# A change to a kernel

A Trainium2 kernel in raw Bass. Each change is traced through the code before it is run; then its result is given, and at the end why.

## The inputs

The reference program's inputs, by name, type and shape:

~~~text
x: float32 [8, 128, 256]
ctx_2048: float32 [8, 128, 256]
mask_Bx1x2048_bf1: bool [8, 1, 256]
mask_BxS2_ik0: int32 [8, 128]
mask_BxS2_bf1: bool [8, 128]
L0_xattn_Wq: float32 [128, 128]
L0_xattn_bq: float32 [128]
L0_xattn_Wk: float32 [128, 128]
L0_xattn_bk: float32 [128]
L0_xattn_Wv: float32 [128, 128]
L0_xattn_bv: float32 [128]
L1_xattn_q_w: float32 [256, 256]
L1_xattn_q_b: float32 [256]
L1_xattn_kv_w: float32 [256, 512]
L1_xattn_kv_b: float32 [512]
L1_xattn_out_w: float32 [256, 256]
L1_xattn_out_b: float32 [256]
L1_xattn_postnorm_w: float32 [256]
L1_xattn_mlp_w1: float32 [256, 1024]
L1_xattn_mlp_b1: float32 [1024]
L1_xattn_mlp_w2: float32 [1024, 256]
L1_xattn_mlp_b2: float32 [256]
L2_xattn_ln1_scale: float32 [256]
L2_xattn_ln1_offset: float32 [256]
L2_xattn_wq1: float32 [256, 2048]
L2_xattn_bq1: float32 [2048]
L2_xattn_wk1: float32 [256, 2048]
L2_xattn_bk1: float32 [2048]
L2_xattn_wv1: float32 [256, 2048]
L2_xattn_bv1: float32 [2048]
L2_xattn_wo1: float32 [2048, 256]
L2_xattn_bo1: float32 [256]
L2_xattn_bias_k1: float32 [1, 1, 16, 128]
L2_xattn_bias_v1: float32 [1, 1, 16, 128]
L2_xattn_ln2_scale: float32 [256]
L2_xattn_ln2_offset: float32 [256]
L2_xattn_wq2: float32 [256, 2048]
L2_xattn_bq2: float32 [2048]
L2_xattn_wk2: float32 [256, 2048]
L2_xattn_bk2: float32 [2048]
L2_xattn_wv2: float32 [256, 2048]
L2_xattn_bv2: float32 [2048]
L2_xattn_wo2: float32 [2048, 256]
L2_xattn_bo2: float32 [256]
L2_xattn_bias_k2: float32 [1, 1, 16, 128]
L2_xattn_bias_v2: float32 [1, 1, 16, 128]
L2_xattn_ln_mlp_scale: float32 [256]
L2_xattn_ln_mlp_offset: float32 [256]
L2_xattn_w_fc1: float32 [256, 1024]
L2_xattn_b_fc1: float32 [1024]
L2_xattn_w_fc2: float32 [1024, 256]
L2_xattn_b_fc2: float32 [256]
L3_xattn_ln1_w: float32 [256]
L3_xattn_ln1_b: float32 [256]
L3_xattn_q_w: float32 [256, 256]
L3_xattn_q_b: float32 [256]
L3_xattn_k_w: float32 [256, 256]
L3_xattn_k_b: float32 [256]
L3_xattn_v_w: float32 [256, 256]
L3_xattn_v_b: float32 [256]
L3_xattn_cproj_w: float32 [256, 256]
L3_xattn_cproj_b: float32 [256]
L3_xattn_ln2_w: float32 [256]
L3_xattn_ln2_b: float32 [256]
L3_xattn_fc_w: float32 [256, 1024]
L3_xattn_fc_b: float32 [1024]
L3_xattn_proj_w: float32 [1024, 256]
L3_xattn_proj_b: float32 [256]
~~~

## The kernel

This version passes the check below. Parts that the changes do not touch are left out, as marked.

~~~python
from contextlib import ExitStack
import numpy as np
import concourse.bass as bass
from concourse import mybir
F32 = mybir.dt.float32
F32R = mybir.dt.float32r
U8 = mybir.dt.uint8
I32 = mybir.dt.int32
ACT = mybir.ActivationFunctionType
ALU = mybir.AluOpType
AX = mybir.AxisListType
P = 128
B = 8
D = 256
KT = D // P
H = 16
DK2 = 128
PAIRS = H // 2
FF = 4 * D
FT = FF // P
GT = FT + 2
PACK = 1024
MASKED = -float(2 ** 100)
Q0_SCALE = 8 ** -0.5
Q2_SCALE = DK2 ** -0.5
PACKS = ["L0w0"]
for _n in (["L0sel", "L1att", "L1sel", "L1w1_", "L1w2_", "L3sel"] + [f"L2p{i}_" for i in range(2 * PAIRS)]
           + ["L2w1_", "L2w2_", "L3att", "L3w1_", "L3w2_"]):
    PACKS += [_n + "0", _n + "1"]
STORED_AT = {n: i for i, n in enumerate(PACKS)}
PACKS = [n for n in PACKS if not n.startswith(("L3sel", "L0w"))]
PACK_AT = {n: i for i, n in enumerate(PACKS)}
PARTS = 4
HI_AT = {}
# ... lines 35 to 37 left out
COLS = {}
# ... lines 39 to 43 left out
NCOLS = sum(w for _, w in COLS.values())
ROWS = ["L0v", "L1v", "L1o", "L1b2", "L2bo1", "L2bo2", "L2b2", "L3v", "L3o", "L3b2"]
ROW_SET = 5
ATT = {
    "L1": dict(iters=4, keys=256, units=2, key_tiles=2, stack_a=2, stack_d=1),
    "L3": dict(iters=4, keys=128, units=1, key_tiles=1, stack_a=2, stack_d=1),
}
STEPS = 4
AFFINE = {"L1r": ("L1w", None), "L2n1": ("L2lw1", "L2lb1"), "L2n2": ("L2lw2", "L2lb2"), "L2nm": ("L2mw", "L2mb"),
          "L3n1": ("L3lw", "L3lb"), "L3nm": ("L3mw", "L3mb")}
T_LAG = 3
PROBS = 4
WO_LATE = 5 - T_LAG
TE_ACT = {"L1": 2, "L3": 2}
L0_STEPS = 4 * B
L0_UNITS = 4 * L0_STEPS
L0_LAG = 9
L0_STACKS = 4
L0_BLOCKS = 5
L0_PTS = 12
L1_START = 140
COVER = {("R", 54): 7, ("R", 125): 10, ("R", 126): 4, ("R", 127): 11}
SEAM_COVER = {("nT", "L2nm", 0): 5, ("nT", "L2nm", 2): 6, ("pq", "L3", 0): 6, ("S", "L3", 2): 9}
LATE = {"L1": ("dq", "dk", "w", "nT"),
        "L3": ("dq", "dk", "pq", "pk", "OUT", "WO", "dv", "w", "nT")}
GROUPS = {"L1r": ((0, 1, 2), (3,)), "L2n1": ((0, 1, 2), (3,)), "L2n2": ((0, 1), (2, 3)), "L2nm": ((0, 1), (2, 3)),
          "L3n1": ((0, 1, 2), (3,)), "L3nm": ((0, 1), (2, 3))}
NORMS = ["ctx", "lat", "L1r", "L2n1", "L2n2", "L2nm", "L3n1", "L3nm"]
def first_order():
    at = {}
    def put(tick, *e, st="L0"):
        at.setdefault(tick, []).append((st, *e))
# ... lines 76 to 133 left out
def att_order(ph):
    c = ATT[ph]
    U = c["units"]
    per_step = 2 * U
    per_it = STEPS * per_step
    total = c["iters"] * per_it
# ... lines 140 to 142 left out
    after = {"L1": "L1r", "L3": "L3nm"}[ph]
    more = {}
    def put(u, *e):
        more.setdefault(u, []).append(e)
# ... lines 147 to 169 left out
        for _, e, k in dense:
            yield (e, 0, k)
    for _, e, k in prep:
        yield (e, 0, k)
    if ph == "L3":
        yield ("nT", "L3n1", 1)
    for u in range(total + T_LAG + 4):
        s, r = divmod(u, per_step)
        if u < total:
            yield ("S", u)
        w = u - T_LAG - 2
        if ph == "L3" and 0 <= u - T_LAG < total:
            yield ("T", u - T_LAG)
        if w >= 0 and w < total and w % U == U - 1:
            yield ("PV", w // U)
            if w % per_it == per_it - 1:
                yield ("OUT", w // per_it)
        if ph == "L1" and 0 <= u - T_LAG < total:
            yield ("T", u - T_LAG)
        for it in range(c["iters"]):
            if w == (it + 1) * per_it + ((WO_LATE if ph == "L3" else 1) if it + 1 < c["iters"] else 0):
                yield ("WO", it)
        if u < total:
            for at, e, k in prep:
                if r == at and s + 1 < c["iters"] * STEPS:
                    yield (e, s + 1, k)
            for at, e, k in dense:
                it, o = divmod(u - at, per_it)
                if o == 0 and it >= 0 and it + 1 < c["iters"]:
                    yield (e, it + 1, k)
        yield from more.get(u, [])
def dense_at(ph, it, e, k):
    order = {"L1": [("dk", 0), ("dq", 0), ("dk", 1)], "L3": [("dk", 0), ("dq", 0)]}[ph]
    return len(order) * it + order.index((e, k)) + 1
BANKED = ("dq", "dk", "dv", "pq", "pk", "pp", "P2", "N", "OUT", "WO", "nT")
# ... lines 205 to 219 left out
def first_keys(p):
    return [("k", p, hd, ch) for hd in range(2) for ch in range(2)]
def unit(g):
    p, r = divmod(g, 8)
    return (r % 2, r // 2) if p % PAIRS == PAIRS - 1 else divmod(r, 4)
def scored(hh):
    p, hd = divmod(hh, 2)
    return 8 * p + (7 + hd if p % PAIRS == PAIRS - 1 else 4 * hd + 4)
def gathered(p, b2):
    return 8 * p + (2 * b2 + 2 if p % PAIRS == PAIRS - 1 else 4 + b2 + 1)
# ... lines 230 to 232 left out
        last = p % PAIRS == PAIRS - 1
# ... lines 234 to 310 left out
        after = {"L1": "L2n1", "L2": "L3n1"}[name]
        yield ("nS", after, 0)
        yield ("nX", after, 0)
    keys = first_keys(0)
# ... lines 315 to 341 left out
QK_AT = {}
for _n, _e in enumerate(e for e in [*mlp_order("L1"), *wide_order()] if e[0] in ("q", "k")):
    QK_AT[_e] = _n + 1
def build(nc, x, ctx_in, mask_t, mask_s2, mask_s3, packs, cols, rows, l2rows, inds, ident_in, out):
    stack = ExitStack()
    with stack:
        def sb(name, shape, dt=F32):
            return stack.enter_context(nc.sbuf_tensor(name, shape, dt))
        def sem(name):
            return stack.enter_context(nc.semaphore(name))
        ps = stack.enter_context(nc.psum_tensor("ps", [P, 8, 512], F32))
        S_BANK, T_BANK, O_BANK, J_BANK = 0, 2, 4, 6
        SCORE_BANKS = {"L1": (0, 1), "L3": (0, 1)}
        OUT_BANKS = {"L1": (4, 5), "L3": (4, 5)}
        L0_S, L0_X, L0_O = (0, 1, 5), (2, 3), 4
        X = sb("X", [P, B, D])
        XH = sb("XH", [P, B, D])
        wraw = sb("wraw", [P, 2, PACK])
        ident = sb("ident", [P, P])
# ... lines 361 to 363 left out
        prob, probT = pt[:, 8:12, :], pt[:, 5:8, :]
        nmax = sb("nmax", [P, 4, 4])
        psums = sb("psums", [P, 4, 4])
        prec = sb("prec", [P, 4, 4])
# ... lines 368 to 371 left out
        nm = sb("nm", [P, 3, 2, 4])
# ... lines 373 to 382 left out
        fs = sb("fs", [P, 10264])
        rs = sb("rs", [P, 15360], F32R)
        def carve(t, at, shape):
            n = int(np.prod(shape))
            names = "abcdef"[:len(shape)]
            kw = {c: k for c, k in zip(names[1:], shape[1:])}
            v = t[:, at:at + n]
            if len(shape) > 1:
                v = v.rearrange(f"p ({' '.join(names)}) -> p {' '.join(names)}", **kw)
            return v, at + n
        def carve2(t, at, shape):
            h, at = carve(t, at, shape)
            l, at = carve(t, at, shape)
            return [h, l], at
# ... lines 397 to 399 left out
        awA, _ = carve2(rs, A1, [4, KT, D])
# ... lines 401 to 409 left out
        kb2, _ = carve(rs, A3, [2, 4, D])
        kbd = [kb2[:, i, :, :] for i in range(2)] + [kb3[:, i, :, :] for i in range(3)]
        aw = {"L1": awA, "L3": awA}
        qs, o = carve(rs, A2, [2, 512])
        dq, o = carve2(rs, o, [2, D])
        dk, o = carve2(rs, o, [2, 512])
        uu, o = carve2(rs, o, [2, 2, P])
        assert o <= 13312
        mk = ht[1][:, :, :, :].rearrange("p f b n -> p (f b n)")
        vt, o = carve(fs, 0, [2, 2, 2, H, 32])
        va, o2 = carve(fs, 0, [2, 2, H, 32])
        nat, o2 = carve(fs, o2, [2, 2, 2, P])
        pv, o2 = carve(fs, o2, [2, 2 * D])
        assert o2 <= o
        ms, o = carve(fs, o, [2, B, D])
        xqk, o = carve(fs, o, [2, D])
        w0, o = carve(fs, o, [3, P])
        msq, o = carve(fs, o, [D])
        assert o <= 10264
        pw = [carve2(rs, A1, [4, 512])[0], carve2(rs, A0, [4, 512])[0]]
        cc, o = carve2(rs, A2, [2, B, P])
        assert o <= 13312
        qT, o = carve(fs, 0, [3, B, P])
        kT, o = carve(fs, o, [3, B, P + 1])
        v2, o = carve(fs, o, [2, B, 2, P])
        assert o <= 10264
        def first_layer(k0, k1):
            return [[t[:, i * FF:(i + 1) * FF] for t in (k0, k1)] for i in range(2)]
        def span(at):
            return carve(rs, at, [2 * FF])[0]
# ... lines 440 to 444 left out
        gfA, _ = carve(fs, 8704, [2, 512])
        gfB, _ = carve(fs, 6168, [2, 512])
# ... lines 447 to 462 left out
        vzero = sem("values_zeroed")
# ... lines 464 to 468 left out
        dch = sem("vector_chain")
        out_done = sem("output_written")
        A = {ph: {n: sem(f"{ph}_{n}") for n in ["hi", "dense", "stA", "stD", "vals", "sm", "mx", "ex", "rc", "nm", "tm", "teA", "teD",
                                                "pm", "oeA", "mask", "oeD", "done"]} for ph in ATT}
        Z = {n: sem(f"L0_{n}") for n in ("mask", "xq", "dense", "st", "sm", "mx", "nl", "s2", "zero", "xm", "ex", "vd", "vals", "pm",
# ... lines 474 to 476 left out
        L = {n: sem(f"L2_{n}") for n in ("qk", "v", "sm", "mx", "ex", "rc", "nm", "tm", "teA", "teD", "pm", "ch", "cl", "acc")}
        M = {m: {n: sem(f"{m}_{n}") for n in ("gelu", "lo", "dn", "out")} for m in ("L1m", "L2m", "L3m")}
        N = {n: {k: sem(f"{n}_{k}") for k in (["hi", "lo"] if n in ("ctx", "lat") else ["stat", "sq", "xh", "a", "lo"])}
             for n in NORMS}
        block = stack.enter_context(nc.Block())
        def C(name, i=0):
            return col[:, COLS[name][0] + i:COLS[name][0] + i + 1]
        def R(name):
            return row[:, ROWS.index(name) % ROW_SET, :]
        def copied(eng, ph, i):
            n = TE_ACT[ph]
            if i % n == 0:
                eng.wait_ge(A[ph]["teA"], i // n + 1)
            else:
                eng.wait_ge(A[ph]["teD"], i - i // n)
        def dense_keys(ph, part, it, m):
            return dk[part][:, m // 2, :] if ph == "L1" else dk[part][:, m // 2, (it % 2) * D:(it % 2 + 1) * D]
        def rows_moved(eng, ph, s):
            before = 0 if ph == "L1" else 6 * 2 * STEPS + 2 * 4
            eng.wait_ge(ks_in[s % 2], 16 * (before + 6 * (s // 2 + 1) + 2 * (s // STEPS + 1)))
        def key_block(s, j):
            r = slice(32 * j, 32 * j + 32)
            return kbd[s % L0_BLOCKS][r, j, :].bitcast(F32), qk[r, s % L0_STACKS, D:2 * D].bitcast(F32)
        def taken(eng, name):
            n = PACK_AT[name]
            eng.wait_ge(w_lo[n % 2], n // 2 + 1)
        def loaded(eng, name):
            n = PACK_AT[name]
            eng.wait_ge(l_in[n % 2], 16 * (n // 2 + 1))
        def scaled(k):
            return XH[:, 2 * k:2 * k + 2, :].rearrange("p q d -> p (q d)")
        def pack_dst(name, part, parts):
            half = int(name[-1])
            base = name[:-1]
# ... lines 511 to 523 left out
            def both_inputs(b0, b1, s):
                sp.dma_start(X[:, b0:b1, :], x[b0:b1].rearrange("b p d -> p b d")).then_inc(s, 16)
                sp.dma_start(XH[:, b0:b1, :], ctx_in[b0:b1].rearrange("b p d -> p b d")).then_inc(s, 16)
            def more_inputs(g):
                both_inputs(max(2 * g, 1), 2 * g + 2, x_in[g])
            def key_blocks(s):
                sp.wait_ge(Z["st"], s + 1)
                if s < L0_BLOCKS:
                    sp.wait_ge(Z["zero"], s + 1)
                else:
                    sp.wait_ge(Z["xm"], 4 * (s - L0_BLOCKS) + 4)
                for j in range(2 if s == 0 else 4):
                    sp.dma_start(*key_block(s, j)).then_inc(kb_in[s % 2], 16)
# ... lines 537 to 559 left out
            def pack(n):
                if n >= 2:
                    sp.wait_ge(w_lo[n % 2], n // 2)
                sp.dma_start(wraw[:, n % 2, :], packs[STORED_AT[PACKS[n]]]).then_inc(l_in[n % 2], 16)
# ... lines 564 to 618 left out
        def _(pe):
            filled = [0]
            freed_by = [[], []]
            def j_bank():
                i = filled[0] % 2
                for s, v in freed_by[i]:
                    pe.wait_ge(s, v)
                return ps[:, J_BANK + i, :]
            def j_full(last, *frees):
                last.then_inc(jm, 1)
                freed_by[filled[0] % 2] = frees
                filled[0] += 1
            def three(dst, w, m, start, stop):
                nc.tensor.matmul(dst, w[0], m[1], start=start, stop=False)
                nc.tensor.matmul(dst, w[1], m[0], start=False, stop=False)
                return nc.tensor.matmul(dst, w[0], m[0], start=False, stop=stop)
            def both(f):
                return [f(0), f(1)]
            def fill(bank, n):
                for _ in range(n):
                    nc.tensor.matmul(bank[:, 0:P], ident[:, :], ident[:, :], start=True, stop=True)
            def cover(*at):
                if at in SEAM_COVER:
                    fill(ps[:, T_BANK, :], SEAM_COVER[at])
# ... lines 643 to 661 left out
            def dense(ph, e, it, k, a):
# ... lines 663 to 668 left out
                W = lambda kind, f, t: both(lambda i: aw[ph][i][:, kind, f, t * P:(t + 1) * P])
# ... lines 670 to 718 left out
            def att(ph, e, i, *k):
                c, a = ATT[ph], A[ph]
                U, KTL = c["units"], c["key_tiles"]
# ... lines 722 to 730 left out
                elif e == "S":
# ... lines 732 to 737 left out
                    if i >= n:
                        pe.wait_ge(a["ex"], i - n + 1)
                    elif ph == "L1":
                        pe.wait_ge(Z["mx"], L0_UNITS)
                    bank = ps[:, SCORE_BANKS[ph][i % n], :]
                    if ph == "L1":
                        if r == 1:
                            rows_moved(pe, ph, s)
                        last = nc.tensor.matmul(bank, qs[:, s % 2, k * D + im * P:k * D + (im + 1) * P],
                                                ks[ph][s % 2][:, (2 * k + im) * 512:(2 * k + im + 1) * 512], start=True, stop=True)
                    else:
                        for g in range(2):
                            if r == 0 and g == 1:
                                rows_moved(pe, ph, s)
                            last = nc.tensor.matmul(bank[:, g * D:(g + 1) * D], qs[:, s % 2, g * D + im * P:g * D + (im + 1) * P],
                                                    ks[ph][s % 2][:, (2 * g + im) * D:(2 * g + im + 1) * D], start=True, stop=True)
                    last.then_inc(a["sm"], 1)
                elif e == "T":
                    pe.wait_ge(a["nm"], i + 1)
                    if i >= 2:
                        copied(pe, ph, i - 2)
                    elif ph == "L1":
                        pe.wait_ge(Z["ex"], L0_UNITS)
                    for k in range(4):
                        last = nc.tensor.transpose(ps[:, T_BANK + i % 2, k * P:(k + 1) * P], prob[:, i % PROBS, k * P:(k + 1) * P],
                                                   ident[:, :])
                    last.then_inc(a["tm"], 1)
                elif e == "PV":
                    it, r = divmod(i, 2 * STEPS)
                    m, im = divmod(r, 2)
                    u1 = (i + 1) * U - 1
                    for u in range(u1 - U + 1, u1 + 1):
                        copied(pe, ph, u)
                    if m == 0:
                        pe.wait_ge(a["vals"], 2 * it + im + 1 if ph == "L1" else it + 1)
                        n = len(OUT_BANKS[ph])
                        if it >= n and im == 0:
                            pe.wait_ge(a["oeD"], it - n + 1)
                        elif ph == "L1" and im == 0:
                            pe.wait_ge(Z["pv"], L0_STEPS // 2)
                    bank = ps[:, OUT_BANKS[ph][it % len(OUT_BANKS[ph])], im * D:(im + 1) * D]
                    begin = m == 0 and im == 0
                    for t in range(KTL):
                        for q in range(4):
                            slot = (i * U + q // nh) % 3
                            c0 = ((q % nh) * KTL + t) * P
                            last = nc.tensor.matmul(bank[32 * q:32 * q + 32, (m // 2) * P:(m // 2 + 1) * P],
                                                    vt[:, it % 2, im, t, 4 * m + q, :], probT[:, slot, c0:c0 + P],
                                                    start=begin and t == 0, stop=m % 2 == 1 and t == KTL - 1,
                                                    skip_group_check=True)
                    last.then_inc(a["pm"], 1)
                elif e == "WO":
                    pe.wait_ge(a["oeD"], i + 1)
                    bank = j_bank()
                    for im in range(2):
# ... lines 793 to 909 left out
            def warm(n):
                for _ in range(n):
                    nc.tensor.matmul(ps[:, L0_O, 0:D], w0[:, 0, :], X[:, 0, :], start=True, stop=True)
# ... lines 913 to 1022 left out
        def _(act):
            taken = [0]
            def j_take():
                j = taken[0]
                taken[0] += 1
                act.wait_ge(jm, j + 1)
                return ps[:, J_BANK + j % 2, :]
            def j_skip():
                taken[0] += 1
            def take(name, part=0, parts=PARTS):
                if name not in HI_AT:
                    return
                loaded(act, name)
                n = PACK_AT[name]
                at = part * (PACK // PARTS)
                nc.scalar.copy(pack_dst(name, part, parts)[0], wraw[:, n % 2, at:at + parts * (PACK // PARTS)])\
                  .then_inc(w_hi[n % 2], parts)
            def norm_step(e, name, k):
                n = N[name]
                affine = AFFINE.get(name)
                if e == "nS":
                    act.wait_ge(n["stat"], k + 1)
                    g = slice(2 * GROUPS[name][k][0], 2 * GROUPS[name][k][-1] + 2)
                    nc.scalar.activation(sd[:, 1, g], sd[:, 0, g], ACT.Sqrt,
                                         bias=eps[:, 1:2] if name == "L1r" else eps[:, 0:1]).then_inc(n["sq"], 1)
                if e != "nT":
                    return
# ... lines 1050 to 1061 left out
            def att(ph, e, i, *k):
# ... lines 1063 to 1073 left out
                elif e == "dk" and ph == "L1":
                    nc.scalar.activation(dk[0][:, k[0], :], j_take(), ACT.Identity, bias=C("L1k", k[0])).then_inc(a["hi"], 1)
                elif e in ("dq", "dk"):
                    bank = j_take()
# ... lines 1078 to 1081 left out
                elif e == "pq":
                    if i >= 2:
                        act.wait_ge(a["sm"], 2 * U * (i - 1))
                    bank = j_take()
                    nc.scalar.activation(qs[:, i % 2, :], bank, ACT.Identity, bias=C("ones1")).then_inc(a["stA"], 1)
                elif e == "pk":
                    if i >= 2:
# ... lines 1089 to 1091 left out
                    bank = j_take()
                    n = 2 * c["keys"]
                    src = bank[0:64, 0:n].rearrange("p (m n) -> p m n", m=2)
                    dst = ks[ph][i % 2][0:64, 0:2 * n].rearrange("p (m h n) -> p m h n", m=2, h=2)
                    nc.scalar.copy(dst[:, :, 0, :], src).then_inc(a["stA"], 1)
                elif e == "S":
                    act.wait_ge(a["mx"], i + 1)
                    if i >= PROBS:
                        act.wait_ge(a["tm"], i - PROBS + 1)
                    elif ph == "L1":
                        act.wait_ge(Z["pm"], L0_STEPS // 2 - 1)
                    for h in range(nh):
                        last = nc.scalar.activation(prob[:, i % PROBS, h * keys:(h + 1) * keys],
                                                    ps[:, SCORE_BANKS[ph][i % len(SCORE_BANKS[ph])], h * keys:(h + 1) * keys], ACT.Exp,
                                                    bias=nmax[:, i % 4, h:h + 1], accum_out=psums[:, i % 4, h:h + 1])
                    last.then_inc(a["ex"], 1)
                elif e == "T":
                    if i % TE_ACT[ph] == 0:
                        act.wait_ge(a["tm"], i + 1)
                        if i >= 3:
                            act.wait_ge(a["pm"], (i - 3) // U + 1)
                        elif ph == "L1":
                            act.wait_ge(Z["pm"], L0_STEPS // 2)
                        nc.scalar.copy(probT[:, i % 3, :], ps[:, T_BANK + i % 2, :]).then_inc(a["teA"], 1)
                elif e == "OUT":
                    act.wait_ge(a["pm"], 2 * STEPS * (i + 1))
                    bank = ps[:, OUT_BANKS[ph][i % len(OUT_BANKS[ph])], :]
                    if i > 0:
                        act.wait_ge(a["done"], i)
                    nc.scalar.copy(uu[0].rearrange("p m t n -> p (m t n)"), bank).then_inc(a["oeA"], 1)
            def wide(order):
                for e in order:
                    if e[0] in ("nS", "nX", "nT"):
                        norm_step(*e)
                    elif e[0] in ("q", "k"):
                        kind, p, hd, ch = e
                        layer, hh = p // PAIRS, 2 * p + hd
                        h = hh % H
                        bank = j_take()
# ... lines 1131 to 1150 left out
                    elif e[0] == "S":
                        g = e[1]
                        act.wait_ge(L["mx"], g + 1)
                        if g >= PROBS:
                            act.wait_ge(L["tm"], g - PROBS + 1)
                        for k in range(2):
                            last = nc.scalar.activation(prob[:, g % PROBS, k * D:k * D + P + 1], ps[:, S_BANK + g % 2, k * D:k * D + P + 1],
                                                        ACT.Exp, bias=nmax[:, g % 4, k:k + 1], accum_out=psums[:, g % 4, k:k + 1])
                        last.then_inc(L["ex"], 1)
                    elif e[0] == "T":
                        g = e[1]
                        if g % 2 == 0:
                            act.wait_ge(L["tm"], g + 1)
                            if g >= 3:
                                act.wait_ge(L["pm"], g - 2)
                            nc.scalar.copy(probT[:, g % 3, 0:D], ps[:, T_BANK, 0:D]).then_inc(L["teA"], 1)
                    elif e[0] == "PV":
                        g = e[1]
                        p = g // 8
                        hd, b2 = unit(g)
                        act.wait_ge(L["pm"], g + 1)
                        if p >= 1:
                            act.wait_ge(L["acc"], 4 * (p - 1) + b2 + 1)
# ... lines 1174 to 1261 left out
        def _(dve):
            taken = [0]
            links = [0]
            def link(ins):
                links[0] += 1
                ins.then_inc(dch, 1)
                dve.wait_ge(dch, links[0])
            def j_take():
                j = taken[0]
                taken[0] += 1
                dve.wait_ge(jm, j + 1)
                return ps[:, J_BANK + j % 2, :]
            def j_skip():
                taken[0] += 1
            def f32(ap):
                return ap.bitcast(F32)
# ... lines 1278 to 1292 left out
            def stats(src, k, s, v, name):
                dve.wait_ge(s, v)
                for b in (2 * k, 2 * k + 1):
                    last = nc.vector.bn_stats(st6[:, b, :], src[:, b, :])
                if k in (GROUPS[name][0][-1], B // 2 - 1):
                    link(last)
# ... lines 1299 to 1359 left out
            def att(ph, e, i, *k):
# ... lines 1361 to 1363 left out
                total = c["iters"] * STEPS * 2 * U
                def reciprocal(u):
                    dve.wait_ge(a["ex"], u + 1)
                    if u >= 4:
                        dve.wait_ge(a["nm"], u - 3)
                    nc.vector.reciprocal(prec[:, u % 4, 0:nh], psums[:, u % 4, 0:nh]).then_inc(a["rc"], 1)
                if e == "w":
                    take(i, *k)
# ... lines 1372 to 1375 left out
                elif e == "dk" and ph == "L1":
                    bank = j_take()
                    dve.wait_ge(a["hi"], dense_at(ph, i, e, k[0]))
                    nc.vector.scalar_tensor_tensor(dk[1][:, k[0], :], bank, C("L1k", k[0]), f32(dk[0][:, k[0], :]),
                                                   ALU.add, ALU.subtract).then_inc(a["dense"], 1)
                elif e in ("dq", "dk"):
                    bank = j_take()
                    dve.wait_ge(a["hi"], dense_at(ph, i, e, k[0]))
                    for t in range(2):
                        hi, lo = [dq[p][:, t, :] if e == "dq" else dense_keys(ph, p, i, 2 * t) for p in range(2)]
                        last = nc.vector.scalar_tensor_tensor(lo, bank[:, t * D:(t + 1) * D], C(ph + e[1], t),
                                                              f32(hi), ALU.add, ALU.subtract)
                    last.then_inc(a["dense"], 1)
                elif e == "dv":
                    if i == 0:
                        dve.wait_ge(vzero, {"L1": 2, "L3": 3}[ph])
                    bank = j_take()
                    for s in range(2):
                        im, t = (k[0], s) if ph == "L1" else (s, 0)
                        src = bank[:, s * D:(s + 1) * D].rearrange("p (t e q d) -> p e t q d", t=2, e=2, q=4)
                        bias = R(ph + "v").rearrange("p (t e q d) -> p e t q d", t=2, e=2, q=4)
                        dst = vt[:, i % 2, im, t, :, :].rearrange("p (t e q) c -> p e t q c", t=2, e=2)
                        for half in range(2):
                            last = nc.vector.tensor_tensor(dst[:, half, :, :, 16 * half:16 * half + 16], src[:, half], bias[:, half],
                                                           ALU.add)
                    last.then_inc(a["vals"], 1)
                elif e == "pq":
                    j_skip()
                elif e == "pk":
                    if i >= 2:
                        dve.wait_ge(a["sm"], 2 * U * (i - 1))
                    else:
                        dve.wait_ge(g_setup, 2 + i if ph == "L1" else 4 + i)
                    bank = j_take()
                    n = 2 * c["keys"]
                    src = bank[64:128, 0:n].rearrange("p (m n) -> p m n", m=2)
                    dst = ks[ph][i % 2][64:128, 0:2 * n].rearrange("p (m h n) -> p m h n", m=2, h=2)
                    nc.vector.tensor_copy(dst[:, :, 1, :], src).then_inc(a["stD"], 1)
                elif e == "S":
                    dve.wait_ge(a["sm"], i + 1)
                    nc.vector.tensor_reduce(nmax[:, i % 4, 0:nh], ps[:, SCORE_BANKS[ph][i % len(SCORE_BANKS[ph])], :].rearrange("p (h n) -> p h n", h=nh),
                                            AX.X, ALU.max, negate=True).then_inc(a["mx"], 1)
                    if i >= 1:
                        reciprocal(i - 1)
                    if i == total - 1:
                        reciprocal(i)
                elif e == "T":
                    if i % TE_ACT[ph]:
                        dve.wait_ge(a["tm"], i + 1)
                        if i >= 3:
                            dve.wait_ge(a["pm"], (i - 3) // U + 1)
                        elif ph == "L1":
                            dve.wait_ge(Z["pm"], L0_STEPS // 2)
                        nc.vector.tensor_copy(probT[:, i % 3, :], ps[:, T_BANK + i % 2, :]).then_inc(a["teD"], 1)
                elif e == "OUT":
                    dve.wait_ge(a["oeA"], i + 1)
                    nc.vector.tensor_tensor(uu[1].rearrange("p m t n -> p (m t n)"), ps[:, OUT_BANKS[ph][i % len(OUT_BANKS[ph])], :],
                                            f32(uu[0].rearrange("p m t n -> p (m t n)")), ALU.subtract).then_inc(a["oeD"], 1)
                elif e == "WO":
                    bank = j_take()
                    dve.wait_ge(ybias, 4 * (0 if ph == "L1" else 5) + i + 1)
                    dst = (XH if ph == "L1" else X)[:, 2 * i:2 * i + 2, :]
                    nc.vector.tensor_tensor(dst, bank.rearrange("p (b n) -> p b n", b=2), dst, ALU.add).then_inc(a["done"], 1)
                    stats(XH if ph == "L1" else X, i, a["done"], i + 1, {"L1": "L1r", "L3": "L3nm"}[ph])
            def wide(order):
                for e in order:
                    if e[0] in ("nS", "nX", "nT"):
                        norm_step(*e)
                    elif e[0] in ("q", "k"):
# ... lines 1445 to 1452 left out
                    elif e[0] == "v":
# ... lines 1454 to 1458 left out
                        nc.vector.tensor_tensor(v2[:, p % 2, 2 * k:2 * k + 2, :, :].rearrange("p b h n -> p b (h n)"), bank,
                                                bvr[:, p % 2, 0:1, :].broadcast_to([P, 2, D]), ALU.add).then_inc(L["v"], 1)
                    elif e[0] == "WO":
                        _, p, b2 = e
# ... lines 1463 to 1467 left out
                        dst = X[:, 2 * b2:2 * b2 + 2, :]
                        nc.vector.tensor_tensor(dst, bank, dst, ALU.add).then_inc(L["acc"], 1)
                        if p % PAIRS == PAIRS - 1:
                            stats(X, b2, L["acc"], 4 * p + b2 + 1, "L2n2" if p < PAIRS else "L2nm")
                    elif e[0] == "S":
                        g = e[1]
                        dve.wait_ge(L["sm"], g + 1)
                        nc.vector.tensor_reduce(nmax[:, g % 4, 0:2],
                                                ps[:, S_BANK + g % 2, :].rearrange("p (h n) -> p h n", h=2)[:, :, 0:P + 1],
                                                AX.X, ALU.max, negate=True).then_inc(L["mx"], 1)
                    elif e[0] == "R":
                        g = e[1]
                        dve.wait_ge(L["ex"], g + 1)
                        if g >= 4:
                            dve.wait_ge(L["nm"], g - 3)
                        nc.vector.reciprocal(prec[:, g % 4, 0:2], psums[:, g % 4, 0:2]).then_inc(L["rc"], 1)
                    elif e[0] == "T":
                        g = e[1]
                        if g % 2 == 1:
                            dve.wait_ge(L["tm"], g + 1)
                            if g >= 3:
                                dve.wait_ge(L["pm"], g - 2)
                            nc.vector.tensor_copy(probT[:, g % 3, 0:D], ps[:, T_BANK + 1, 0:D]).then_inc(L["teD"], 1)
                    elif e[0] == "PV":
# ... lines 1492 to 1533 left out
            def key_mask(c):
                nc.vector.tensor_scalar(mk[0:1, c], mt8[0:1, :, :].rearrange("p a b -> p (a b)")[:, c], 0.0, MASKED, ALU.is_equal, ALU.mult)\
                  .then_inc(Z["mask"], 1)
            key_mask(slice(0, D))
            take("L0sel0")
            def second_mask():
                nc.vector.tensor_copy(indr[0:1, :], pt[0:1, 2, P:2 * P])
                nc.vector.tensor_scalar(mb13[0:1, :], pt[0:1, 3:6, :].bitcast(I32).rearrange("p a b -> p (a b)")[:, 0:B * P],
                                        0.0, MASKED, ALU.is_equal, ALU.mult).then_inc(A["L1"]["mask"], 1)
            def l0(e, i, *k):
# ... lines 1544 to 1596 left out
                elif e == "S":
# ... lines 1598 to 1601 left out
                    nc.vector.tensor_reduce(nm[:, s % 3, im, 2 * p:2 * p + 2],
                                            ps[:, L0_S[i % len(L0_S)], :].rearrange("p (h n) -> p h n", h=2),
                                            AX.X, ALU.max, negate=True).then_inc(Z["mx"], 1)
                elif e == "P2":
                    bank = j_take()
                    if i >= 2:
                        dve.wait_ge(Z["xm"], 4 * (i - 2) + 4)
                    nc.vector.tensor_tensor(qs2[:, i % 2, :], bank[:, 0:D], f32(qk[:, i % L0_STACKS, 0:D]), ALU.add).then_inc(Z["s2"], 1)
                elif e == "N":
                    b = i // 2
                    bank = j_take().rearrange("p (g c) -> p g c", c=32)
                    if i >= 4 and i % 2 == 0:
                        dve.wait_ge(Z["oeA"], b - 1)
                    rc = rcp[:, i % 2, :]
                    link(nc.vector.reciprocal(rc, bank[:, :, 16]))
# ... lines 1617 to 1623 left out
            for st, *e in late(first_order(), LATE["L1"], "L1"):
                l0(*e) if st == "L0" else att(st, *e)
            nc.vector.tensor_scalar(mb13[0:1, :], mraw3[:, :], 0.0, MASKED, ALU.is_equal, ALU.mult).then_inc(A["L3"]["mask"], 1)
            for e in mlp_order("L1"):
                mlp("L1", e)
# ... lines 1629 to 1637 left out
        def _(pool):
            glinks = [0]
            def link(ins):
                glinks[0] += 1
                ins.then_inc(g_link, 1)
                pool.wait_ge(g_link, glinks[0])
            def normalise(a, u, nh, keys, stride):
                pool.wait_ge(a["rc"], u + 1)
                pr = prob[:, u % PROBS, :].rearrange("p (h n) -> p h n", n=stride)[:, 0:nh, 0:keys]
                nc.gpsimd.tensor_tensor(pr, pr, prec[:, u % 4, 0:nh].unsqueeze(2).broadcast_to([P, nh, keys]), ALU.mult)\
                  .then_inc(a["nm"], 1)
            def zero_keys(ph):
                nc.gpsimd.memset(ks[ph][0].bitcast(F32), 0.0)
                nc.gpsimd.memset(ks[ph][1].bitcast(F32), 0.0).then_inc(g_setup, 1)
            def zero_values():
                nc.gpsimd.memset(fs[:, 0:4096], 0.0).then_inc(vzero, 1)
            def att(ph, e, i, *k):
                c, a = ATT[ph], A[ph]
                U, keys = c["units"], c["keys"]
                if e == "S":
                    normalise(a, i, 4 // U, keys, keys)
                    if ph == "L1" and i in (4, 14):
                        pool.wait_ge(Z["vd"], B)
                        pool.wait_ge(fin, 4 if i == 4 else 8)
                    if ph == "L1" and (4 <= i < 8 or 14 <= i < 18):
                        add_row(XH, "L1o", i - 4 if i < 8 else i - 10)
                    if ph == "L1" and 20 <= i < 20 + B:
                        add_row(X, "L1b2", i - 20)
                    if ph == "L3" and 1 <= i <= B:
                        add_row(X, "L3o", i - 1)
            def add_row(dst, name, b):
                ins = nc.gpsimd.tensor_tensor(dst[:, b, :], X[:, b, :], R(name), ALU.add)
                if b % 2:
                    ins.then_inc(ybias, 1)
            link(nc.gpsimd.memset(NM.rearrange("p a b c -> p (a b c)").bitcast(F32), 0.0))
            link(nc.gpsimd.memset(indk.bitcast(F32), 0.0))
            link(nc.gpsimd.memset(mk.bitcast(F32), 0.0))
            for c in (25, 26):
                link(nc.gpsimd.memset(indk[32:33, :].rearrange("p (g c) -> p g c", c=32)[:, :, c].bitcast(F32), 1.0))
            nc.gpsimd.memset(mk[32:33, :].bitcast(F32), 1.0).then_inc(g_setup, 1)
            pool.wait_ge(g_setup, 1)
            for i in range(2):
                nc.gpsimd.memset(kbd[i].rearrange("p j n -> p (j n)").bitcast(F32), 0.0).then_inc(Z["zero"], 1)
            pool.wait_ge(w_lo[0], 1)
            link(nc.gpsimd.memset(va.rearrange("p a t h c -> p (a t h c)"), 0.0))
            nc.gpsimd.memset(va.rearrange("p a t h c -> p (a t h) c")[:, :, 16], 1.0).then_inc(vzero, 1)
            for i in range(2, L0_BLOCKS):
                nc.gpsimd.memset(kbd[i].rearrange("p j n -> p (j n)").bitcast(F32), 0.0).then_inc(Z["zero"], 1)
            def l0(e, i, *k):
                if e == "dl" and i > 0:
                    pool.wait_ge(Z["xq"], i + 1)
                    if i >= 2:
                        pool.wait_ge(Z["st"], 4 * (i - 1))
                    src = xqk.rearrange("p a n -> p (a n)")
                    hi, lo = dqk[:, i % 2, 0, :], dqk[:, i % 2, 1, :]
                    link(nc.gpsimd.tensor_copy(hi, src))
                    nc.gpsimd.tensor_tensor(lo, src, hi.bitcast(F32), ALU.subtract).then_inc(Z["dense"], 1)
                elif e == "vq":
                    pool.wait_ge(Z["vd"], i + 1)
                    for t in range(2):
                        v = va[:, i % 2, t, :, 0:8]
                        last = nc.gpsimd.tensor_tensor(va[:, i % 2, t, :, 8:16], v, v, ALU.mult)
                    last.then_inc(Z["vals"], 1)
                elif e == "NL":
                    pool.wait_ge(Z["mx"], 4 * i + 4)
                    if i >= 3:
                        pool.wait_ge(Z["s2"], i - 2)
                    src = nm[:, i % 3, :, :]
                    cols = NM[:, i % 3, :, :].rearrange("p m (g c) -> p m g c", c=32)
                    link(nc.gpsimd.tensor_copy(cols[:, :, :, 25], src))
                    nc.gpsimd.tensor_tensor(cols[:, :, :, 26], src, cols[:, :, :, 25].bitcast(F32), ALU.subtract).then_inc(Z["nl"], 1)
                elif e == "xn":
                    pool.wait_ge(Z["dense"], i + 1)
                    if i == 0:
                        pool.wait_ge(l0n, 1)
                    nc.gpsimd.tensor_scalar(X[:, i, :], X[:, i, :], mv[:, i, 0:1], sd[:, 3, i:i + 1], ALU.subtract, ALU.mult)\
                      .then_inc(xn_done, 1)
                elif e == "vr":
                    pool.wait_ge(Z["oeA"], i + 1)
                    if i > 0:
                        pool.wait_ge(l0var, i)
                    link(nc.gpsimd.tensor_tensor(msq, ms[:, 0, i, :], ms[:, 0, i, :], ALU.mult))
                    link(nc.gpsimd.tensor_tensor(ms[:, 1, i, :], ms[:, 1, i, :], msq, ALU.subtract))
                    nc.gpsimd.tensor_scalar(ms[:, 1, i, :], ms[:, 1, i, :], 0.0, None, ALU.max).then_inc(l0var, 1)
                elif e == "mul":
                    two = slice(2 * i, 2 * i + 2)
                    pool.wait_ge(l0dev, i // 2 + 1)
                    pool.wait_ge(xn_done, 2 * i + 2)
                    nc.gpsimd.tensor_tensor(X[:, two, :], X[:, two, :], ms[:, 1, two, :], ALU.mult).then_inc(l0mul, 1)
                elif e == "zk":
                    if i == 0:
                        pool.wait_ge(Z["sm"], L0_UNITS)
                        pool.wait_ge(Z["s2"], L0_STEPS)
                    else:
                        pool.wait_ge(Z["xm"], L0_UNITS)
                    nc.gpsimd.memset(ks["L1"][i].bitcast(F32), 0.0).then_inc(g_setup, 1)
                elif e == "zv":
                    pool.wait_ge(Z["oeA"], B)
                    zero_values()
            for st, *e in first_order():
                l0(*e) if st == "L0" else att(st, *e)
            for layer in range(2):
                pool.wait_ge(N[f"L2n{layer + 1}"]["xh"], B)
                if layer == 1:
                    pool.wait_ge(rowb_in, 16)
                for u in range(8 * PAIRS):
                    if layer == 0 and u == 2 * B:
                        nc.gpsimd.memset(ks["L3"][0].bitcast(F32), 0.0).then_inc(g_setup, 1)
                    normalise(L, 8 * PAIRS * layer + u, 2, P, D)
                    if u < B:
                        add_row(X, f"L2bo{layer + 1}", u)
            pool.wait_ge(N["L2nm"]["xh"], B)
            for b in range(B):
                if b % 2 == 0:
                    pool.wait_ge(M["L2m"]["gelu"], 2 * b + 1)
                add_row(X, "L2b2", b)
                part = nc.gpsimd.memset(fs[:, 512 * b:512 * (b + 1)], 0.0)
            part.then_inc(vzero, 1)
            pool.wait_ge(M["L2m"]["out"], B // 2)
            nc.gpsimd.memset(ks["L3"][1].bitcast(F32), 0.0).then_inc(g_setup, 1)
            pool.wait_ge(N["L3n1"]["xh"], B)
            for e in att_order("L3"):
                att("L3", *e)
            for b in range(B):
                if b % 2 == 0:
                    pool.wait_ge(N["L3nm"]["xh"], b + 2)
                    pool.wait_ge(M["L3m"]["gelu"], max(2 * b + 1, 3))
                add_row(X, "L3b2", b)
def selection(ph):
    S = np.zeros((4, 4, P, P), np.float32)
# ... lines 1768 to 1779 left out
def kernel(**inputs):
# ... lines 1781 to 1783 left out
    def tiles(w):
        return w.reshape(-1, P, w.shape[1]).transpose(1, 0, 2)
    def flat(*ws):
        return np.concatenate([w.reshape(P, -1) for w in ws], 1)
    packs = [np.concatenate([flat(*(g[f"L0_xattn_W{k}"].T for k in "qkv")), np.zeros((P, PACK - 3 * P), np.float32)], 1)]
    def add(w):
        assert w.shape == (P, 2 * PACK), w.shape
        packs.extend([w[:, :PACK], w[:, PACK:]])
    def out_rows(w):
        return w.reshape(2, 2, 4, 16, D).transpose(0, 2, 1, 3, 4).reshape(D, D)
# ... lines 1794 to 1840 left out
    for name, a in arrays.items():
        a = np.ascontiguousarray(a)
        sent[f"in_{name}"] = a
        args.append(nc.dram_tensor(f"in_{name}", a.shape, mybir.dt.from_np(a.dtype), kind="ExternalInput").ap())
    args.append(nc.dram_tensor("out_0", (B, P, D), F32, kind="ExternalOutput").ap())
# ... lines 1846 to 1849 left out
~~~

## The check

Each version is built for the chip and then run in the instruction-level simulator with its race detector on. The run must end, and the outputs must be finite and agree with the reference within bounds. A version can fail by a data race, a semaphore race, a deadlock, NaN or inf, wrong values, a read of memory that it has not written, or a refusal by the build. The simulator fills memory that was never written with NaN and refuses most reads of bytes that still belong to an earlier tile.

## Change 1, to the kernel above

~~~diff
--- before.py
+++ after.py
@@ -14,6 +14,7 @@
 D = 256
 KT = D // P
 H = 16
+HD = D // H
 DK2 = 128
 PAIRS = H // 2
 FF = 4 * D
@@ -53,7 +54,6 @@
           "L3n1": ("L3lw", "L3lb"), "L3nm": ("L3mw", "L3mb")}
 T_LAG = 3
 PROBS = 4
-WO_LATE = 5 - T_LAG
 TE_ACT = {"L1": 2, "L3": 2}
 L0_STEPS = 4 * B
 L0_UNITS = 4 * L0_STEPS
@@ -182,12 +182,17 @@
             yield ("T", u - T_LAG)
         if w >= 0 and w < total and w % U == U - 1:
             yield ("PV", w // U)
-            if w % per_it == per_it - 1:
+            if ph == "L1" and w % per_it == per_it - 1:
                 yield ("OUT", w // per_it)
+        if ph == "L3" and 1 <= w <= total:
+            yield ("NO", w - 1)
+        for it in range(c["iters"] if ph == "L3" else 0):
+            if w == (it + 1) * per_it + (1 if it + 1 < c["iters"] else 0):
+                yield ("OUT", it)
         if ph == "L1" and 0 <= u - T_LAG < total:
             yield ("T", u - T_LAG)
         for it in range(c["iters"]):
-            if w == (it + 1) * per_it + ((WO_LATE if ph == "L3" else 1) if it + 1 < c["iters"] else 0):
+            if w == (it + 1) * per_it + (4 if ph == "L3" and it + 1 < c["iters"] else 1 if ph == "L3" or it + 1 < c["iters"] else 0):
                 yield ("WO", it)
         if u < total:
             for at, e, k in prep:
@@ -421,6 +426,7 @@
         nat, o2 = carve(fs, o2, [2, 2, 2, P])
         pv, o2 = carve(fs, o2, [2, 2 * D])
         assert o2 <= o
+        attn, _ = carve(fs, o, [2, 2, D])
         ms, o = carve(fs, o, [2, B, D])
         xqk, o = carve(fs, o, [2, D])
         w0, o = carve(fs, o, [3, P])
@@ -489,6 +495,9 @@
                 eng.wait_ge(A[ph]["teA"], i // n + 1)
             else:
                 eng.wait_ge(A[ph]["teD"], i - i // n)
+        def sums(i):
+            at = i // 2 % 4 * P
+            return ps[:, O_BANK + i % 2, at:at + P].rearrange("p (q c) -> p q c", q=4)
         def dense_keys(ph, part, it, m):
             return dk[part][:, m // 2, :] if ph == "L1" else dk[part][:, m // 2, (it % 2) * D:(it % 2 + 1) * D]
         def rows_moved(eng, ph, s):
@@ -753,7 +762,7 @@
                                                     ks[ph][s % 2][:, (2 * g + im) * D:(2 * g + im + 1) * D], start=True, stop=True)
                     last.then_inc(a["sm"], 1)
                 elif e == "T":
-                    pe.wait_ge(a["nm"], i + 1)
+                    pe.wait_ge(a["nm" if ph == "L1" else "ex"], i + 1)
                     if i >= 2:
                         copied(pe, ph, i - 2)
                     elif ph == "L1":
@@ -762,6 +771,26 @@
                         last = nc.tensor.transpose(ps[:, T_BANK + i % 2, k * P:(k + 1) * P], prob[:, i % PROBS, k * P:(k + 1) * P],
                                                    ident[:, :])
                     last.then_inc(a["tm"], 1)
+                elif e == "PV" and ph == "L3":
+                    it, r = divmod(i, 2 * STEPS)
+                    m, im = divmod(r, 2)
+                    copied(pe, ph, i)
+                    if r == 0:
+                        pe.wait_ge(a["vals"], it + 1)
+                    if i >= 8:
+                        pe.wait_ge(a["nm"], i - 7)
+                    for q in range(4):
+                        last = nc.tensor.matmul(sums(i)[:, q, 0:HD + 1], probT[:, i % 3, q * P:(q + 1) * P],
+                                                vt[:, it % 2, im, 0, 4 * m + q, 0:HD + 1], start=True, stop=True)
+                    last.then_inc(a["pm"], 1)
+                elif e == "OUT" and ph == "L3":
+                    pe.wait_ge(a["nm"], 2 * STEPS * (i + 1))
+                    bank = j_bank()
+                    for im in range(2):
+                        for t in range(2):
+                            last = nc.tensor.transpose(bank[:, (2 * im + t) * P:(2 * im + t + 1) * P], attn[:, i % 2, im, t * P:(t + 1) * P],
+                                                       ident[:, :])
+                    j_full(last, (a["oeA"], i + 1), (a["oeD"], i + 1))
                 elif e == "PV":
                     it, r = divmod(i, 2 * STEPS)
                     m, im = divmod(r, 2)
@@ -1101,9 +1130,12 @@
                     elif ph == "L1":
                         act.wait_ge(Z["pm"], L0_STEPS // 2 - 1)
                     for h in range(nh):
-                        last = nc.scalar.activation(prob[:, i % PROBS, h * keys:(h + 1) * keys],
-                                                    ps[:, SCORE_BANKS[ph][i % len(SCORE_BANKS[ph])], h * keys:(h + 1) * keys], ACT.Exp,
-                                                    bias=nmax[:, i % 4, h:h + 1], accum_out=psums[:, i % 4, h:h + 1])
+                        p_h = prob[:, i % PROBS, h * keys:(h + 1) * keys]
+                        s_h = ps[:, SCORE_BANKS[ph][i % len(SCORE_BANKS[ph])], h * keys:(h + 1) * keys]
+                        if ph == "L1":
+                            last = nc.scalar.activation(p_h, s_h, ACT.Exp, bias=nmax[:, i % 4, h:h + 1], accum_out=psums[:, i % 4, h:h + 1])
+                        else:
+                            last = nc.scalar.activation(p_h, s_h, ACT.Exp, bias=nmax[:, i % 4, h:h + 1])
                     last.then_inc(a["ex"], 1)
                 elif e == "T":
                     if i % TE_ACT[ph] == 0:
@@ -1114,8 +1146,11 @@
                             act.wait_ge(Z["pm"], L0_STEPS // 2)
                         nc.scalar.copy(probT[:, i % 3, :], ps[:, T_BANK + i % 2, :]).then_inc(a["teA"], 1)
                 elif e == "OUT":
-                    act.wait_ge(a["pm"], 2 * STEPS * (i + 1))
-                    bank = ps[:, OUT_BANKS[ph][i % len(OUT_BANKS[ph])], :]
+                    if ph == "L1":
+                        act.wait_ge(a["pm"], 2 * STEPS * (i + 1))
+                        bank = ps[:, OUT_BANKS[ph][i % len(OUT_BANKS[ph])], :]
+                    else:
+                        bank = j_take()
                     if i > 0:
                         act.wait_ge(a["done"], i)
                     nc.scalar.copy(uu[0].rearrange("p m t n -> p (m t n)"), bank).then_inc(a["oeA"], 1)
@@ -1391,7 +1426,12 @@
                         dve.wait_ge(vzero, {"L1": 2, "L3": 3}[ph])
                     bank = j_take()
                     for s in range(2):
-                        im, t = (k[0], s) if ph == "L1" else (s, 0)
+                        if ph == "L3":
+                            last = nc.vector.tensor_tensor(vt[:, i % 2, s, 0, :, 0:HD],
+                                                           bank[:, s * D:(s + 1) * D].rearrange("p (h d) -> p h d", d=HD),
+                                                           R("L3v").rearrange("p (h d) -> p h d", d=HD), ALU.add)
+                            continue
+                        im, t = k[0], s
                         src = bank[:, s * D:(s + 1) * D].rearrange("p (t e q d) -> p e t q d", t=2, e=2, q=4)
                         bias = R(ph + "v").rearrange("p (t e q d) -> p e t q d", t=2, e=2, q=4)
                         dst = vt[:, i % 2, im, t, :, :].rearrange("p (t e q) c -> p e t q c", t=2, e=2)
@@ -1415,10 +1455,20 @@
                     dve.wait_ge(a["sm"], i + 1)
                     nc.vector.tensor_reduce(nmax[:, i % 4, 0:nh], ps[:, SCORE_BANKS[ph][i % len(SCORE_BANKS[ph])], :].rearrange("p (h n) -> p h n", h=nh),
                                             AX.X, ALU.max, negate=True).then_inc(a["mx"], 1)
-                    if i >= 1:
+                    if ph == "L1" and i >= 1:
                         reciprocal(i - 1)
-                    if i == total - 1:
+                    if ph == "L1" and i == total - 1:
                         reciprocal(i)
+                elif e == "NO":
+                    it, r = divmod(i, 2 * STEPS)
+                    m, im = divmod(r, 2)
+                    dve.wait_ge(a["pm"], i + 1)
+                    if r == 0 and it >= 2:
+                        dve.wait_ge(a["oeA"], it - 1)
+                    link(nc.vector.reciprocal(prec[:, i % 4, 0:4], sums(i)[:, :, HD]))
+                    dst = attn[:, it % 2, im, (m // 2) * P:(m // 2 + 1) * P].rearrange("p (q e d) -> p e q d", q=4, e=2)[:, m % 2, :, :]
+                    nc.vector.tensor_tensor(dst, sums(i)[:, :, 0:HD], prec[:, i % 4, 0:4].unsqueeze(2).broadcast_to([P, 4, HD]),
+                                            ALU.mult).then_inc(a["nm"], 1)
                 elif e == "T":
                     if i % TE_ACT[ph]:
                         dve.wait_ge(a["tm"], i + 1)
@@ -1428,8 +1478,9 @@
                             dve.wait_ge(Z["pm"], L0_STEPS // 2)
                         nc.vector.tensor_copy(probT[:, i % 3, :], ps[:, T_BANK + i % 2, :]).then_inc(a["teD"], 1)
                 elif e == "OUT":
+                    bank = ps[:, OUT_BANKS[ph][i % len(OUT_BANKS[ph])], :] if ph == "L1" else j_take()
                     dve.wait_ge(a["oeA"], i + 1)
-                    nc.vector.tensor_tensor(uu[1].rearrange("p m t n -> p (m t n)"), ps[:, OUT_BANKS[ph][i % len(OUT_BANKS[ph])], :],
+                    nc.vector.tensor_tensor(uu[1].rearrange("p m t n -> p (m t n)"), bank,
                                             f32(uu[0].rearrange("p m t n -> p (m t n)")), ALU.subtract).then_inc(a["oeD"], 1)
                 elif e == "WO":
                     bank = j_take()
@@ -1655,7 +1706,8 @@
                 c, a = ATT[ph], A[ph]
                 U, keys = c["units"], c["keys"]
                 if e == "S":
-                    normalise(a, i, 4 // U, keys, keys)
+                    if ph == "L1":
+                        normalise(a, i, 4 // U, keys, keys)
                     if ph == "L1" and i in (4, 14):
                         pool.wait_ge(Z["vd"], B)
                         pool.wait_ge(fin, 4 if i == 4 else 8)
@@ -1664,6 +1716,7 @@
                     if ph == "L1" and 20 <= i < 20 + B:
                         add_row(X, "L1b2", i - 20)
                     if ph == "L3" and 1 <= i <= B:
+                        pool.wait_ge(a["ex"], i)
                         add_row(X, "L3o", i - 1)
             def add_row(dst, name, b):
                 ins = nc.gpsimd.tensor_tensor(dst[:, b, :], X[:, b, :], R(name), ALU.add)
@@ -1751,8 +1804,10 @@
                 if b % 2 == 0:
                     pool.wait_ge(M["L2m"]["gelu"], 2 * b + 1)
                 add_row(X, "L2b2", b)
-                part = nc.gpsimd.memset(fs[:, 512 * b:512 * (b + 1)], 0.0)
-            part.then_inc(vzero, 1)
+                if b < 2:
+                    ones = nc.gpsimd.memset(vt[:, b, :, 0, :, HD], 1.0)
+                if b == 1:
+                    ones.then_inc(vzero, 1)
             pool.wait_ge(M["L2m"]["out"], B // 2)
             nc.gpsimd.memset(ks["L3"][1].bitcast(F32), 0.0).then_inc(g_setup, 1)
             pool.wait_ge(N["L3n1"]["xh"], B)
~~~

### Trace

1. The hunks, in order.
 - Constants: `HD = 16` is added and `WO_LATE` (2) goes.
 - `att_order`: L3 gains `NO` at w = i+1. L3 `OUT` moves to w = 9, 17, 25, 32 and L3 `WO` to w = 12, 20, 28, 33.
 - `attn` is carved from `fs` after `vt`. `sums(i)` views PSUM bank 4 + i%2 at columns (i//2%4)*128.
 - PE, L3: `T` waits on `ex`; `PV` yields queries by 17; `OUT` transposes `attn` into a J bank.
 - ACT, L3: exp loses `accum_out`; `OUT` takes a J bank.
 - DVE, L3: `dv` is packed by head; the reciprocals of `S` go; `NO` is new; `OUT` uses J.
 - Pool, L3: no `normalise`; an `ex` wait before `add_row`; ones in column 16 of `vt` replace the zeroing.

2. Does the event loop reach the last events? `total` = 32 and u runs to 38, so w = u-5 ends at 33. `NO` 31 is yielded at w = 32, before `OUT` 3 in the same pass, and `WO` 3 at w = 33. The L1 branch of the `WO` expression still gives 1 and then 0. The `more` and `late` bodies are left out, so their placement against the later `WO` cannot be checked.

3. Space: `vt` is 2*2*2*16*32 = 4096, so `attn` occupies 4096..5119 of `fs`. It aliases `ms` of the first layer and `kT` (3072..6167). `gfB` starts at 6168 and `gfA` at 8704. L3 follows the norm of all of layer 2, whose inputs need every `kT` read, so those aliases are dead. Some carves are left out.

4. Who writes the value operand? `dv` writes columns 0:16 of all 16 heads for both s. Pool writes column 16 of `vt[:, 0]` at b = 0 and of `vt[:, 1]` at b = 1, each for both im and t = 0. The increment at b = 1 takes `vzero` from 2 to 3, the value L3 `dv` 0 waits for. `PV` reads 0:17 only, so the missing zeros in 17:32 are never read. Pool waited `L2nm` `xh` >= 8 before these writes, after the scores that read `qT`. Iterations 2 and 3 rewrite only 0:16, and the ones survive.

5. Layout. For unit i, m = r//2 and im = r%2. The head is 4m+q, as before. The stationary operand is probT, keys by queries, and the output is queries by 17 at stride 32. `NO` places it at column (m//2)*128 + 32q + 16(m%2) + d. After the transpose the partition is 32q+16e+d and the column block 2*im+t. The old `dv` rearrange `(t e q d)` gave the same head order and rows, so WO gets the same matrix. Each `attn` column is written once per iteration. Column 16 sums the exps, whose maximum is 1, so the reciprocal is finite.

6. Operands: reciprocal reads one PSUM tensor, and the multiply reads one PSUM and one SBUF tensor. The `prec` result goes through `link`, which closes the same-engine read after write. `start=True` four times in a bank clears bits, not data, and nothing accumulates across matmuls.

7. Buffer reuse. `prob` slot i%4: exp i waits `tm` >= i-3, the transpose of unit i-4. `nmax` slot: DVE `S` i waits `sm` i+1, and PE `S` i had waited `ex` i-1, so exp i-4 is over. `probT` slot i%3: the copy waits `pm` >= i-2. `attn`: `NO` 16 waits `oeA` >= 1 and `NO` 24 waits `oeA` >= 2, each after the transposes of the same half. `uu[0]` waits `done`.

8. Could the waits form a cycle? PE `OUT` 0 at w = 9 needs `nm` >= 8, which DVE reaches at w = 8 from `PV` 7 at w = 7. `NO` 16 at w = 17 needs ACT `OUT` 0 from w = 9. `NO` 24 needs ACT `OUT` 1, which needs `WO` 0 from w = 12. `OUT` 3 needs `NO` 31, yielded before it. J takes: `OUT` is already in `LATE["L3"]` with the other J users, and PE, ACT and DVE each count it once. No cycle appears in printed lines.

9. Pool: for i = 1..8 it waits `ex` >= i, reached by exp i-1, and adds `L3o` rows. `ybias` still rises on odd rows. The removed `rc` waits guarded only `prec` and `prob`, which Pool no longer touches.

10. The sums banks, by bytes: `PV` 8 writes bank 4 at columns 0..127, last used by unit 0, and waits `nm` >= 1, which `NO` 0 supplies. `PV` 31 waits `nm` >= 24, so `NO` 23 is done. Byte reuse is closed.

11. The same banks, by bank: does anything hold `PV` i until `NO` i-2 has finished reading bank 4 + i%2? Take i = 10. `PV` 10 writes bank 4 at columns 128..; `NO` 8 reads bank 4 at columns 0... The direct wait is `nm` >= 3, so only `NO` 2 is certain. Other PE waits before `PV` 10: `S` 15 needs `ex` >= 14, hence DVE `S` 13. `T` 12 needs `ex` >= 13. `copied(10)` is `teA` >= 6, an ACT copy. `copied(9)` was a DVE copy at u = 12.

12. DVE order is `S` 13, `NO` 7, `S` 14, `T` 11, `NO` 8. The latest DVE event PE knows of is `S` 13, which precedes `NO` 7; it proves only `NO` 6. `NO` 8 comes at u = 14 and may still be reading while PE writes bank 4 at u = 15. The first such pair is `PV` 2 against `NO` 0, with no `nm` wait at all because i < 8: `S` 7 proves DVE `S` 5, while `NO` 0 stands at u = 6. The `OUT` wait on `nm` >= 8 orders one point per iteration only. Dense and `pq`/`pk` waits are partly left out, but J frees occur only at some units.

13. Does disjoint bytes excuse it? The Trainium skill's PSUM page says a TensorE write and a VectorE read of one bank and quadrant at once raise a collision even at disjoint columns, and that guarding is by bank and quadrant. Both accesses here span all 128 partitions. The older L3 code let PE enter an output bank only after `oeD` of its previous iteration, and the score, T and J banks are likewise freed whole.

14. Weighing. Layout, ones, `attn` reuse and the wait graph hold on the printed lines. The one opening is the per-bank order of `PV` i against `NO` i-2, guarded by bytes (`nm` i-7) only. ACT's exp chain may usually keep PE behind, so it rests on whether order or actual overlap is judged. The forecast is a PSUM bank conflict, with real doubt left.

Verdict before the run: it fails with a data race (chance of passing: 46 in 100).

### Result

The version failed with a data race.

~~~text
PsumBankConflict: PSUM bank conflict (core 0): PE WRITE(ps) and the earlier DVE READ(ps) both use PSUM bank 4, partitions 0-31, and nothing orders them: the earlier instruction is DVE instruction #1550 and engine PE is only synchronized with DVE instructions through #1547.
Prior Instruction I-17565 : DVE TensorTensor wait:S[vector_chain]>=135 out=[dt.float32@fs_set+4096:[[10264, 128], [32, 4], [1, 16]]] in=[dt.float32@ps_set+2048:[[4096, 128], [32, 4], [1, 16]], dt.float32@prec_set:[[16, 128], [1, 4], [0, 16]]] op=AluOpType.mult  update:S[L3_nm]++1
Current Instruction I-9283 :  PE Matmult wait:S[L3_teA]>=2 out=[dt.float32@ps_set+2176:[[4096, 128], [1, 17]]] in=[dt.float32@fs_set+128:[[10264, 128], [1, 17]], dt.float32@pt_set+3584:[[6144, 128], [1, 128]]] start_tensor_calc=True stop_tensor_calc=True tile_size=(128, 128) tile_position=(0, 0) 
~~~

## Trying a fix

Step 12 found it: the write at ps_set+2176 (column 128 of bank 4, L3_teA>=2) is PV 2; #1550, reading ps_set+2048 into fs_set+4096, is NO 0's multiply, beyond PE's known #1547. PV i must await NO i-2, so nm >= i-1 from i = 2.

~~~diff
--- before.py
+++ after.py
@@ -778,6 +778,6 @@
                     if r == 0:
                         pe.wait_ge(a["vals"], it + 1)
-                    if i >= 8:
-                        pe.wait_ge(a["nm"], i - 7)
+                    if i >= 2:
+                        pe.wait_ge(a["nm"], i - 1)
                     for q in range(4):
                         last = nc.tensor.matmul(sums(i)[:, q, 0:HD + 1], probT[:, i % 3, q * P:(q + 1) * P],
~~~

Each increment of nm sits on the multiply, the last read of its bank, so a bank is handed back whole. NO i-2 stands one pass of u before PV i and needs PV i-2 plus earlier events, so the tighter wait should close no cycle. The remaining risk is a second fault in left-out lines: the aliases of attn, or the late placement of OUT and WO among the J takes. Chance of passing: 82 in 100.

The patched version deadlocked.

~~~text
DeadlockException: Deadlock detected!
simulate(): machine quiescent with 18 timeline(s) still parked — deadlock:
  Core 0: DVE waits for PE, PE waits for DVE.
  Core 0: DVE is stuck at I-17672 (TensorReduce, kernel.py:1456): L3_sm (Sem162) is 15 and must be >= 16. PE I-9511 (Matmult, kernel.py:761) would add 1, but comes 4 instructions after I-9506, where PE is stuck; 16 more instructions would add to it.
  Core 0: PE is stuck at I-9506 (Matmult, kernel.py:723): L3_oeD (Sem173) is 0 and must be >= 1. DVE I-17675 (TensorTensor, kernel.py:1483) would add 1, but c
~~~

### A second try, on top of the first

The first fault is gone; another one that it hid now shows. With L3_sm at 15, DVE stands at S 15 and PE at the J fill before it, wanting oeD >= 1. The change made OUT 0 fill J at u = 14 through j_full(last, ..., (a["oeD"], i + 1)). The second fill after it reuses that bank, yet precedes S 15. DVE's OUT 0, I-17675, follows I-17672: likely late, left out, holds it past the next S because LATE["L3"] names OUT. DVE must take OUT 0 in its own pass. WO goes too: it frees J by DVE alone, and WO 2, now at u = 33, would likely be held past OUT 3, breaking the order of takes. The message is cut after "but c".

~~~diff
--- before.py
+++ after.py
@@ -66,5 +66,5 @@
 SEAM_COVER = {("nT", "L2nm", 0): 5, ("nT", "L2nm", 2): 6, ("pq", "L3", 0): 6, ("S", "L3", 2): 9}
 LATE = {"L1": ("dq", "dk", "w", "nT"),
-        "L3": ("dq", "dk", "pq", "pk", "OUT", "WO", "dv", "w", "nT")}
+        "L3": ("dq", "dk", "pq", "pk", "dv", "w", "nT")}
 GROUPS = {"L1r": ((0, 1, 2), (3,)), "L2n1": ((0, 1, 2), (3,)), "L2n2": ((0, 1), (2, 3)), "L2nm": ((0, 1), (2, 3)),
           "L3n1": ((0, 1, 2), (3,)), "L3nm": ((0, 1), (2, 3))}
~~~

DVE then runs OUT 0 after NO 8 and before S 15, so oeD reaches 1 and PE can go on to S 15. Fills held from the pass before are likely released by the S in front of OUT or WO, which keeps the J order. The doubt is in the left-out late and more: an nT held past u = 31 might swap takes, and the norm after WO 1, now at u = 25, might wait too early. Chance of passing: 70 in 100.

The patched version passed the check.

The passing run confirms both edits together; the patched version was not run on a chip. The `nm` wait cures the bank order, and taking `OUT` out of `LATE["L3"]` cures the wait cycle. DVE gives up its lag for `OUT` and `WO` in L3. Taking out `OUT` without `WO` was not tested: the need to take out `WO`, and "frees J by DVE alone", rest on left-out lines, as does the reading of `late`.

## Why change 1 failed

The first rule is in the message and the Trainium skill's PSUM page: PE and DVE may not use one bank and quadrant unordered, even at disjoint columns. By that page, overlapping accesses raise PSUM_COLLISION and spoil data on a chip; the overlap itself was not run. The passing kernel ordered bank entry with `pe.wait_ge(a["oeD"], it - n + 1)`.

The second rule concerns program order. A fill of a shared ring may wait only for a release that its consumer can reach without anything that the filling engine issues after that fill. Before the change, L3 `OUT` read its own output bank and filled no J bank, so DVE could run it late without holding up the freeing of a J bank. PE `WO` did wait for its `oeD` before its own J fill, but came in a later pass. The change turned it into a J user and left its lag in `LATE["L3"]`.

The trace in hindsight. Steps 11 and 12 decided the first run, with the bank rule of step 13. It settles step 14's doubt: missing order is judged, not measured overlap.

Step 8 missed the second fault. It took the presence of `OUT` in `LATE["L3"]` as reassurance and counted the J takes, but not when DVE frees the bank. Its "No cycle appears in printed lines" left the real cycle open, since `late` and the prep positions are left out.

Step 9's "guarded only `prec` and `prob`" is unproven: the removed wait also held back `add_row`, where an `ex` wait now stands. Step 12's pair of `PV` 2 and `NO` 0 is the one that the first message reports, but its example of `PV` 10 against `NO` 8 is wrong. The second message puts a wait for `oeD` >= 1 on PE before `S` 15, hence before `PV` 10, and DVE `OUT` 0, which gives that count, comes after `NO` 8. That wait stands in lines left out.

To carry over. When PE outputs that another engine drains are packed into column slots of a shared PSUM bank, check that each PE write is ordered, directly or through other waits, after every earlier drain of that bank in the same quadrants, not merely of its own columns, including the first trips that a guard such as `i >= 8` skips. When an event becomes a user of a bank ring, check also that its consumer frees the bank before it waits for anything that PE issues after the fill that needs the bank again.
